# A change to a kernel

A Trainium2 kernel in raw Bass. Each change is traced through the code before it is run; then its result is given, and at the end why.

## The inputs

The reference program's inputs, by name, type and shape:

~~~text
x: float32 [2, 1024, 256]
ctx_1024: float32 [2, 77, 256]
L0_attn_Wq: float32 [256, 256]
L0_attn_bq: float32 [256]
L0_attn_Wk: float32 [256, 256]
L0_attn_bk: float32 [256]
L0_attn_Wv: float32 [256, 256]
L0_attn_bv: float32 [256]
L0_attn_q_scale: float32 [16]
L0_attn_q_bias: float32 [16]
L0_attn_k_scale: float32 [16]
L0_attn_k_bias: float32 [16]
L0_attn_v_scale: float32 [16]
L0_attn_v_bias: float32 [16]
L0_attn_Wo: float32 [256, 256]
L0_attn_bo: float32 [256]
L0_xattn_Wq: float32 [256, 256]
L0_xattn_bq: float32 [256]
L0_xattn_Wk: float32 [256, 256]
L0_xattn_bk: float32 [256]
L0_xattn_Wv: float32 [256, 256]
L0_xattn_bv: float32 [256]
L0_xattn_Wo: float32 [256, 256]
L0_xattn_bo: float32 [256]
L0_ffn_router_w: float32 [8, 256]
L0_ffn_router_b: float32 [8]
L0_ffn_expert_w: float32 [8, 256, 256]
L0_ffn_expert_b: float32 [8, 256]
L1_attn_qkv_w: float32 [256, 768]
L1_attn_qkv_b: float32 [768]
L1_attn_out_w: float32 [256, 256]
L1_attn_out_b: float32 [256]
L1_xattn_Wq: float32 [256, 256]
L1_xattn_bq: float32 [256]
L1_xattn_Wk: float32 [256, 256]
L1_xattn_bk: float32 [256]
L1_xattn_Wv: float32 [256, 256]
L1_xattn_bv: float32 [256]
L1_xattn_gamma: float32 [256]
L1_xattn_beta: float32 [256]
L1_ffn_Wr: float32 [256, 8]
L1_ffn_br: float32 [8]
L1_ffn_W1: float32 [8, 256, 1024]
L1_ffn_b1: float32 [8, 1024]
L1_ffn_W2: float32 [8, 1024, 256]
L1_ffn_b2: float32 [8, 256]
~~~

## The kernel

This version passes the check below. Parts that the changes do not touch are left out, as marked.

~~~python
from contextlib import ExitStack
import concourse.bass as bass
from concourse import mybir
F32 = mybir.dt.float32
BF16 = mybir.dt.bfloat16
I32 = mybir.dt.int32
U32 = mybir.dt.uint32
ALU = mybir.AluOpType
ACT = mybir.ActivationFunctionType
AX = mybir.AxisListType
P = 128
B, S, D = 2, 1024, 256
KD = D // P
NH, HD = 16, 16
T = B * S // P
TB = T // B
C = 77
E, F = 8, 1024
KF = F // P
BANK = 512
G = 4
NG = NH // G
NU = B * NG
SLOT = 32
# ... lines 25 to 28 left out
KS = NSLOT * HD
# ... lines 30 to 32 left out
SCALE = HD ** -0.5
# ... lines 34 to 40 left out
class Region:
    def __init__(self, arena, size):
        self.arena, self.size, self.at = arena, size, 0
    def f32(self, n):
        a = self.at
        self.at += n
        assert self.at <= self.size, (self.at, self.size)
        return self.arena[:, a:a + n]
    def bf16(self, n):
        return self.f32((n + 1) // 2).bitcast(BF16)
def fills(causal):
    out = []
    for i in range(TB):
        keys = (i + 1) * P if causal else S
        for k in range(0, keys, BANK):
            out.append((i, k // BANK, min(BANK, keys - k)))
    return out
def build(nc, a, out):
# ... lines 59 to 65 stand in the diff
            return sems[name]
        SIZE = 53200
        arena = ctx.enter_context(nc.sbuf_tensor("arena", [P, SIZE], F32))
        PS = ctx.enter_context(nc.psum_tensor("banks", [P, 8, BANK], F32))
        R = Region(arena, SIZE)
        def scratch(name, shape, dt=F32):
            return nc.dram_tensor(name, shape, dt, kind="Internal").ap()
        parts_dram = [scratch(f"parts{l}", [2, NPART, B * D, S], BF16) for l in range(2)]
        v_dram = [scratch(f"v{l}", [NU, P, TB, G * SLOT]) for l in range(2)]
        xs_dram = [scratch(f"sorted{l}", [NS * P, D]) for l in range(2)]
# ... lines 76 to 79 left out
        hT = R.f32(KD * B * S).rearrange("p (k n) -> p k n", k=KD)
        ident = R.f32(P)
# ... lines 82 to 94 left out
        wr = [R.f32(KD * E).rearrange("p (k e) -> p k e", k=KD) for _ in range(2)]
        br = [R.f32(E) for _ in range(2)]
        base_mark = R.at
# ... lines 98 to 101 left out
        ln_scale = R.f32(3 * HD).rearrange("p (s d) -> p s d", s=3)
        ln_bias = R.f32(3 * HD).rearrange("p (s d) -> p s d", s=3)
# ... lines 104 to 112 left out
        kblk = [R.f32(B * KD * 8 * C).rearrange("p (b k j c) -> p b k j c", b=B, k=KD, j=8) for _ in range(2)]
        xv = [R.f32(B * NH * SLOT).rearrange("p (b h s) -> p b h s", b=B, h=NH) for _ in range(2)]
        work_mark = R.at
        PW = NPART * 4 * S // 2
        KST_AT = work_mark + PW
        PROB_AT = work_mark + 2 * PW
# ... lines 119 to 125 left out
        def prepare(block):
            R.at = SIZE - ZW - P
# ... lines 128 to 130 left out
            def _(sp):
                def load(dst, src, name):
                    sp.dma_start(dst, src).then_inc(sem(name), 16)
                for b in range(B):
                    for t in range(0, TB, 4):
                        load(x[:, b * TB + t:b * TB + t + 4, :],
                             a["x"][b].rearrange("(t p) d -> p t d", p=P)[:, t:t + 4, :], "x_in")
# ... lines 138 to 144 left out
                load(w_out[0], a["L0_attn_Wo"].rearrange("(k p) n -> p k n", p=P), "w_in")
                load(b_out[0], a["L0_attn_bo"].partition_broadcast(P), "w_in")
                load(xb_out, a["L0_xattn_bo"].partition_broadcast(P), "w_in")
                for k in range(4):
                    load(b_qk1[:, k:k + 1], a["L1_attn_qkv_b"][k * P:(k + 1) * P].unsqueeze(1), "w_in")
                load(w_out[1], a["L1_attn_out_w"].rearrange("(k p) n -> p k n", p=P), "w_in")
                load(b_out[1], a["L1_attn_out_b"].partition_broadcast(P), "w_in")
                load(gamma, a["L1_xattn_gamma"].partition_broadcast(P), "w_in")
                load(beta, a["L1_xattn_beta"].partition_broadcast(P), "w_in")
                load(wr[1], a["L1_ffn_Wr"].rearrange("(k p) e -> p k e", p=P), "w_in")
                load(br[0], a["L0_ffn_router_b"].partition_broadcast(P), "w_in")
                load(br[1], a["L1_ffn_br"].partition_broadcast(P), "w_in")
                sp.wait_ge(sem("zeroed"), 1)
                for l in range(2):
                    rows = xs_dram[l].rearrange("(p r) d -> p (r d)", p=P)
                    for n0 in range(0, NS * D, ZW):
                        w = min(ZW, NS * D - n0)
                        sp.dma_start(rows[:, n0:n0 + w], zero_tile[:, 0:w]).then_inc(sem("xs_clear"), 16)
            @block.gpsimd
            def _(pool):
                pool.memset(zero_tile, 0.0).then_inc(sem("zeroed"), 1)
                pool.memset(tmp, 0.0).then_inc(sem("const"), 1)
                pool.memset(onesf, 1.0).then_inc(sem("const"), 1)
                pool.memset(onesb, 1.0).then_inc(sem("const"), 1)
                pool.memset(hmask, 1.0).then_inc(sem("const"), 1)
                for l in range(2):
                    pool.memset(xv[l][:, :, :, 0:HD], 0.0).then_inc(sem("const"), 1)
                    pool.memset(xv[l][:, :, :, HD:SLOT], 1.0).then_inc(sem("const"), 1)
                pool.iota(count, pattern=[[1, 32]], base=0, channel_multiplier=0,
                          allow_small_or_imprecise_dtypes=True).then_inc(sem("const"), 1)
                pool.iota(order, pattern=[[-1, E]], base=E, channel_multiplier=0,
                          allow_small_or_imprecise_dtypes=True).then_inc(sem("const"), 1)
                pool.wait_ge(sem("const"), 10)
                pool.affine_select(out=ident, in_=tmp, compare_op=ALU.not_equal, fill=1.0, base=0,
                                   pattern=[[-1, P]], channel_multiplier=1).then_inc(sem("const"), 1)
                pool.affine_select(out=hmask, in_=hmask, compare_op=ALU.is_ge, fill=0.0, base=0,
                                   pattern=[[-HD, 8]], channel_multiplier=1).then_inc(sem("const"), 1)
                pool.affine_select(out=upper, in_=onesb, compare_op=ALU.is_gt, fill=0.0, base=0,
                                   pattern=[[1, P]], channel_multiplier=-1).then_inc(sem("const"), 1)
                pool.affine_select(out=future, in_=tmp, compare_op=ALU.is_ge, fill=MASKED, base=0,
                                   pattern=[[-1, P]], channel_multiplier=1).then_inc(sem("const"), 1)
                pool.affine_select(out=futureT, in_=tmp, compare_op=ALU.is_ge, fill=MASKED, base=0,
                                   pattern=[[1, P]], channel_multiplier=-1).then_inc(sem("const"), 1)
                pool.wait_ge(sem("const"), 15)
                pool.affine_select(out=hmask, in_=hmask, compare_op=ALU.is_ge, fill=0.0, base=HD - 1,
                                   pattern=[[HD, 8]], channel_multiplier=-1).then_inc(sem("const"), 1)
                pool.tensor_copy(identb, ident).then_inc(sem("const"), 1)
        def centre(block):
            @block.vector
            def _(dve):
                dve.wait_ge(sem("w0_in"), W0_IN)
                flat = w_qkv[0].rearrange("p k (h d) -> p (k h) d", d=HD)
                dve.tensor_reduce(cmean, flat, AX.X, ALU.add).then_inc(sem("centre"), 1)
                dve.wait_ge(sem("centre"), 1)
                dve.tensor_scalar(cmean, cmean, 1.0 / HD, None, ALU.mult).then_inc(sem("centre"), 1)
                dve.wait_ge(sem("centre"), 2)
                dve.tensor_tensor(flat, flat, cmean.unsqueeze(2).to_broadcast([P, 9 * NH, HD]),
                                  ALU.subtract).then_inc(sem("centre"), 1)
        def prepare_cross(block):
            H = Region(h.rearrange("p t d -> p (t d)"), T * D)
            W = Region(w_qkv[1].rearrange("p k n -> p (k n)"), 3 * 3 * D)
            R.at = SMALL_AT
# ... lines 207 to 216 left out
            def _(sp):
# ... lines 218 to 220 left out
                for (n, _), dst in zip(xw_names, xw_raw):
                    load(dst, a[n].rearrange("(k p) n -> p k n", p=P), "xw_in")
                load(ctx_raw[0:C], a["ctx_1024"].rearrange("b c d -> c b d"), "xw_in")
                load(wr_raw[0:E], a["L0_ffn_router_w"], "xw_in")
                for l in range(2):
                    for dst, n in ((xq_b[l], "bq"), (xk_b[l], "bk")):
                        for k in range(KD):
                            load(dst[:, k:k + 1], a[f"L{l}_xattn_{n}"][k * P:(k + 1) * P].unsqueeze(1), "xw_in")
                    load(xv_b[l][0:C], a[f"L{l}_xattn_bv"].partition_broadcast(C), "xw_in")
            def turn():
                @block.tensor
# ... lines 232 to 238 stand in the diff
                        for ko in range(KD):
                            for ki in range(KD):
                                mm = pe.transpose(PS[:, n % 2, (ki * KD + ko) * P:(ki * KD + ko + 1) * P],
                                                  xw_raw[n][:, ko, ki * P:(ki + 1) * P], ident)
                        mm.then_inc(sem("xwT_ps"), 1)
                    for b in range(B):
                        for k in range(KD):
                            mm = pe.transpose(PS[:, 2, (k * B + b) * C:(k * B + b + 1) * C],
                                              ctx_raw[0:C, b, k * P:(k + 1) * P], ident[0:C, 0:C])
                    for k in range(KD):
                        mm = pe.transpose(PS[:, 2, BANK - (2 - k) * E:BANK - (1 - k) * E], wr_raw[0:E, k * P:(k + 1) * P], ident[0:E, 0:E])
# ... lines 250 to 255 stand in the diff
                            if n >= 2:
                                pe.wait_ge(sem("kt"), n - 1)
                            for k in range(KD):
                                mm = pe.matmul(PS[:, 3 + n % 2, 0:B * C], xw_t[2 * l][:, k, half * P:(half + 1) * P],
                                               ctxT[:, k, :], start=(k == 0), stop=(k == KD - 1))
                            mm.then_inc(sem("kt_ps"), 1)
                            n += 1
                    n = 0
                    for l in range(2):
                        for b in range(B):
# ... lines 266 to 273 left out
                def _(dve):
                    dve.wait_ge(sem("xs_clear"), XS_CLEAR)
                    dve.wait_ge(sem("const"), CONST)
# ... lines 277 to 286 left out
                    dve.tensor_copy(wr[0], PS[:, 2, BANK - KD * E:BANK].rearrange("p (k e) -> p k e", k=KD)).then_inc(sem("wr"), 1)
                    dve.tensor_copy(ctxT, PS[:, 2, 0:KD * B * C].rearrange("p (k n) -> p k n", k=KD)).then_inc(sem("ctxT"), 1)
                    n = 0
                    for l in range(2):
                        for half in range(KD):
                            dve.wait_ge(sem("kt_ps"), n + 1)
                            if n:
                                dve.wait_ge(sem("kblk"), n * B)
# ... lines 295 to 297 left out
                            for b in range(B):
                                dve.tensor_tensor(kblk[l][:, b, half], kt_raw[:, 0, b * C:(b + 1) * C].unsqueeze(1).to_broadcast([P, 8, C]),
                                                  hmask.unsqueeze(2).to_broadcast([P, 8, C]), ALU.mult).then_inc(sem("kblk"), 1)
                            n += 1
                    n = 0
                    for l in range(2):
                        for b in range(B):
                            dve.wait_ge(sem("vx_ps"), n + 1)
                            if n:
                                dve.wait_ge(sem("xv"), n)
                            dst = xv[l][0:C, b, :, 0:HD]
                            dve.tensor_tensor(vx_raw[0:C], PS[0:C, 5 + n % 2, 0:D], xv_b[l][0:C], ALU.add).then_inc(sem("vx"), 1)
                            dve.wait_ge(sem("vx"), n + 1)
                            if l == 1:
                                dve.tensor_tensor(vx_mask[0:C], vx_raw[0:C], vx_raw[0:C], ALU.is_equal).then_inc(sem("vxm"), 1)
                                dve.wait_ge(sem("vxm"), b + 1)
                                dve.copy_predicated(dst, vx_mask[0:C].rearrange("p (h d) -> p h d", h=NH),
                                                    vx_raw[0:C].rearrange("p (h d) -> p h d", h=NH)).then_inc(sem("xv"), 1)
                            else:
                                dve.tensor_copy(dst, vx_raw[0:C].rearrange("p (h d) -> p h d", h=NH)).then_inc(sem("xv"), 1)
# ... lines 318 to 323 stand in the diff
        def ln(block, s, x_sem, x_val, stats_due=True, router=None, banks=(4, 5, 6, 7)):
            NBT = len(banks)
            @block.vector
            def _(dve):
                if stats_due:
                    dve.wait_ge(sem(x_sem), x_val)
                    for t in range(T):
                        dve.bn_stats(stats[:, t, :], x[:, t, :]).then_inc(sem(s + "_st"), 1)
                for t in range(T):
                    dve.wait_ge(sem(s + "_st"), t + 1)
                    dve.bn_aggr(mv[:, t, :], stats[:, t, :]).then_inc(sem(s + "_mv"), 1)
                dve.wait_ge(sem(s + "_mv"), T)
                dve.tensor_scalar(std, mv[:, :, 1], LN_EPS, None, ALU.add).then_inc(sem(s + "_var"), 1)
                dve.wait_ge(sem(s + "_std"), 1)
                dve.reciprocal(rstd, std).then_inc(sem(s + "_rstd"), 1)
                dve.wait_ge(sem(s + "_rstd"), 1)
# ... lines 340 to 345 stand in the diff
                act.activation(std, std, ACT.Sqrt).then_inc(sem(s + "_std"), 1)
                for t in range(T):
                    act.wait_ge(sem(s + "_tr"), t + 1)
                    act.copy(hT[:, :, t * P:(t + 1) * P],
# ... lines 350 to 362 stand in the diff
                    pe.wait_ge(sem("wr"), 1)
                for t in range(T):
                    pe.wait_ge(sem(s + "_h"), t + 1)
                    if t >= NBT:
                        pe.wait_ge(sem(s + "_hT"), t - NBT + 1)
# ... lines 368 to 377 stand in the diff
                pool.wait_ge(sem(s + "_h"), T)
                pool.wait_ge(sem(wsem), wval)
                pool.tensor_tensor(x, x, bias.unsqueeze(1).to_broadcast([P, T, D]), ALU.add).then_inc(sem(s + "_xb"), 1)
        def split_chunks(s, u_bufs, source, dest):
            def act_part(act, i):
                if i < 16:
                    views, ready, val = source(i)
                    act.wait_ge(sem(ready), val)
                    if i >= 3:
                        act.wait_ge(sem(s + "_s3"), i - 2)
                    for at, ps, bias, scale in views:
                        act.activation(u_bufs[i % 3][at], ps, ACT.Identity, bias=bias, scale=scale).then_inc(sem(s + "_u"), 1)
                    for at, ps, bias, scale in views:
                        act.activation(dest(i, 0)[at], ps, ACT.Identity, bias=bias, scale=scale).then_inc(sem(s + "_s1"), 1)
                if i >= 1 and i - 1 < 16:
                    act.wait_ge(sem(s + "_r1"), i)
                    src = u_bufs[(i - 1) % 3]
                    act.activation(dest(i - 1, 1), src, ACT.Identity).then_inc(sem(s + "_s2"), 1)
            def second_rest(pool, i):
                if i < 16:
                    pool.wait_ge(sem(s + "_s1"), (i + 1) * len(source(i)[0]))
                    pool.tensor_tensor(u_bufs[i % 3], u_bufs[i % 3], dest(i, 0), ALU.subtract).then_inc(sem(s + "_r1"), 1)
            def third_rest(eng, i):
                if i >= 1 and i - 1 < 16:
                    eng.wait_ge(sem(s + "_s2"), i)
                    eng.wait_ge(sem(s + "_r1"), i)
                    eng.tensor_tensor(dest(i - 1, 2), u_bufs[(i - 1) % 3], dest(i - 1, 1), ALU.subtract).then_inc(sem(s + "_s3"), 1)
            return act_part, second_rest, third_rest
        def store_parts(sp, s, l, b, parts):
            sp.wait_ge(sem(s + "_s3"), 8 * (b + 1))
# ... lines 408 to 414 left out
        def parts_buffers():
            R.at = work_mark
            first = R.bf16(NPART * 4 * S)
            R.at = PROB_AT
            second = R.bf16(NPART * 4 * S)
            return [p.rearrange("p (n c t) -> p n c t", n=NPART, c=4) for p in (first, second)]
        def stack_buffers():
            R.at = work_mark
            qst = [R.bf16(G * S).rearrange("p (j t) -> p j t", j=G) for _ in range(NST)]
            kst = [R.bf16(G * S).rearrange("p (j t) -> p j t", j=G) for _ in range(NST)]
            spare = hT.rearrange("p k n -> p (k n)")
# ... lines 426 to 429 left out
        def load_unit(sp, l, u):
            r = u % NST
            qst, kst, vst, _ = stack_buffers()
            for slot in range(NSLOT):
                for st, qk, part in ((qst, 0, QUERY_PARTS[slot]), (kst, 1, KEY_PARTS[slot])):
                    sp.dma_start(st[r][slot * HD:(slot + 1) * HD],
                                 parts_dram[l][qk, part].rearrange("(u j d) t -> u d j t", j=G, d=HD)[u]
# ... lines 437 to 463 left out
        def qkv0(block):
# ... lines 465 to 467 left out
            ub = [R.f32(BANK) for _ in range(3)]
            K = Region(arena, PROB_AT)
            K.at = KST_AT
# ... lines 471 to 485 left out
            def _(pe):
                pe.wait_ge(sem(s + "_lnb"), 4)
                for n in range(4):
                    mm = pe.transpose(PS[:, 4, n * P:(n + 1) * P], ln_rep[:, n * P:(n + 1) * P], ident)
                mm.then_inc(sem(s + "_lnt"), 1)
            @block.vector
            def _(dve):
                dve.wait_ge(sem("w0_in"), W0_IN)
                for n, src in enumerate((ln_scale[:, 0], ln_scale[:, 1], ln_bias[:, 0], ln_bias[:, 1])):
                    dve.tensor_copy(ln_rep[:, n * P:(n + 1) * P].rearrange("p (j d) -> p j d", d=HD),
                                    src.unsqueeze(1).to_broadcast([P, 8, HD])).then_inc(sem(s + "_lnb"), 1)
# ... lines 497 to 499 left out
            def _(pe):
                pe.wait_ge(sem("centre"), 3)
                for i in range(T + 4):
                    if i < T:
# ... lines 504 to 507 left out
                        for n0, nw in ((0, BANK), (BANK, 3 * D - BANK)):
                            for k in range(KD):
                                mm = pe.matmul(PS[:, b0 + n0 // BANK, 0:nw], hT[:, k, i * P:(i + 1) * P],
                                               w_qkv[0][:, k, n0:n0 + nw], start=(k == 0), stop=(k == KD - 1))
                        mm.then_inc(sem(s + "_ps"), 1)
                    if i >= 4:
# ... lines 514 to 517 left out
                        for c in range(4):
                            mm = pe.transpose(PS[:, 4 + t % 2, c * P:(c + 1) * P], cb[t % 4][:, c * P:(c + 1) * P], ident)
                        mm.then_inc(sem(s + "_tr"), 1)
            @block.vector
            def _(dve):
                dve.wait_ge(sem("centre"), 3)
                for i in range(T + 2):
# ... lines 525 to 532 left out
                    if 1 <= i <= T:
                        t = i - 1
                        dve.wait_ge(sem(s + "_sq"), t + 1)
                        dve.tensor_reduce(ss[t % 4], sq[t % 2].rearrange("p (h d) -> p h d", d=HD), AX.X,
                                          ALU.add).then_inc(sem(s + "_ss"), 1)
                        dve.wait_ge(sem(s + "_ss"), t + 1)
                        dve.tensor_scalar(ss[t % 4], ss[t % 4], 1.0 / HD, L0_EPS, ALU.mult, ALU.add).then_inc(sem(s + "_var"), 1)
                    if i >= 2:
                        t = i - 2
                        dve.wait_ge(sem(s + "_std"), t + 1)
                        dve.reciprocal(ss[t % 4], ss[t % 4]).then_inc(sem(s + "_rs"), 1)
                        dve.wait_ge(sem(s + "_rs"), t + 1)
                        c48 = cb[t % 4].rearrange("p (h d) -> p h d", d=HD)
                        dve.tensor_tensor(c48, c48, ss[t % 4].unsqueeze(2).to_broadcast([P, 3 * NH, HD]),
# ... lines 547 to 562 left out
            def _(pool):
                for v in vt:
                    pool.memset(v[:, :, HD:SLOT], 1.0).then_inc(sem(s + "_vpad"), 1)
                def values(t):
                    v = cb[t % 4].rearrange("p (s h d) -> p s h d", s=3, d=HD)[:, 2]
                    pool.wait_ge(sem(s + "_n"), t + 1)
                    pool.tensor_tensor(v, v, ln_scale[:, 2].unsqueeze(1).to_broadcast([P, NH, HD]), ALU.mult).then_inc(sem(s + "_n2"), 1)
# ... lines 570 to 574 left out
                    pool.tensor_tensor(vt[t % 2][:, :, 0:HD], v, ln_bias[:, 2].unsqueeze(1).to_broadcast([P, NH, HD]),
# ... lines 576 to 585 left out
        def qkv1(block):
            s = "q1"
            parts = parts_buffers()
            u_bufs = [R.f32(BANK) for _ in range(3)]
# ... lines 590 to 596 left out
            def dest(i, n):
                b, m, half = where(i)
                return parts[b][:, n, m, half * BANK:(half + 1) * BANK]
            act_split, second_rest, third_rest = split_chunks(s, u_bufs, source, dest)
            @block.tensor
            def _(pe):
                pe.wait_ge(sem("w1_in"), W1_IN)
                pe.wait_ge(sem("ln3_hT"), T)
                for i in range(16):
# ... lines 606 to 608 left out
                    for k in range(KD):
                        mm = pe.matmul(PS[:, 4 + i % 2, :], w_qkv[1][:, k, m * P:(m + 1) * P],
                                       hT[:, k, b * S + half * BANK:b * S + (half + 1) * BANK],
# ... lines 612 to 615 left out
                    for k in range(KD):
                        mm = pe.matmul(PS[:, 6 + i % 2, 0:D], hT[:, k, i * P:(i + 1) * P], w_qkv[1][:, k, 2 * D:3 * D],
# ... lines 618 to 620 left out
            def _(act):
                act.wait_ge(sem("w_in"), W_IN)
# ... lines 623 to 625 left out
            def _(pool):
                pool.wait_ge(sem("e0_x"), T)
                for v in vt:
                    pool.memset(v[:, :, HD:SLOT], 1.0).then_inc(sem(s + "_vpad"), 1)
# ... lines 630 to 632 left out
            def _(dve):
                dve.wait_ge(sem("w1_in"), W1_IN)
                for t in range(T + 1):
# ... lines 636 to 643 left out
                    dve.tensor_tensor(vt[t % 2][:, :, 0:HD], PS[:, 6 + t % 2, 0:D].rearrange("p (h d) -> p h d", d=HD),
                                      w_qkv[1][:, 2, 2 * D:3 * D].rearrange("p (h d) -> p h d", d=HD),
# ... lines 646 to 649 left out
        def attention(block, l, causal):
# ... lines 651 to 653 left out
            R.at = SMALL_AT + 1024
# ... lines 655 to 659 left out
            rs = R.f32(TB * G).rearrange("p (t j) -> p t j", t=TB)
# ... lines 661 to 667 left out
            for kt in range(TB):
                lo = kt * P if causal else 0
                for j in range(G):
                    for c0 in range(0, S, BANK):
                        if c0 + BANK > lo:
                            items.append((kt, j, max(lo, c0), c0 + BANK))
# ... lines 674 to 678 left out
            def pv_width(kt, bank):
                return 4 * min(BANK, max(0, (bank + 1) * BANK - (kt * P if causal else 0)))
            WORK = sum(c1 - c0 for _, _, c0, c1 in items) + BANK + sum(pv_width(kt, 0) + pv_width(kt, 1) for kt in range(TB - 1))
# ... lines 682 to 685 left out
            def _(sp):
# ... lines 687 to 696 left out
                if l == 0:
                    sp.wait_ge(sem("xv"), 2 * B)
                    sp.dma_start(w_qkv[1][:, 0:KD, :], a["L1_attn_qkv_w"].rearrange("(k p) n -> p k n", p=P)).then_inc(sem("w1_in"), 16)
                    sp.dma_start(w_qkv[1][:, 2, :], a["L1_attn_qkv_b"].partition_broadcast(P)).then_inc(sem("w1_in"), 16)
            @block.tensor
            def _(pe):
# ... lines 703 to 706 left out
                def pass1(u, f):
# ... lines 708 to 712 left out
                    if f < NF:
                        j, i, kb, w = unit_fills[f]
                        diag = causal and kb == i * P // BANK
                        mm = pe.matmul(PS[:, f % NBK, 0:w], qst[r][0:KS, j, i * P:(i + 1) * P],
                                       kst[r][0:KS, j, kb * BANK:kb * BANK + w], start=True, stop=not diag)
# ... lines 718 to 735 left out
                def pv(u, kt, bank):
                    r = u[1] % NST
                    lo = kt * P if causal else 0
                    c0, c1 = max(lo, bank * BANK), (bank + 1) * BANK
                    if c0 < c1:
# ... lines 741 to 743 left out
                        lastk = TB - 1 if not causal or bank == 1 else BANK // P - 1
# ... lines 745 to 749 left out
                def turn_output(u):
                    pe.wait_ge(sem(s + "_o"), count(u, 1, 2))
                    for t in range(TB):
                        mm = pe.transpose(opsum[:, t * P:(t + 1) * P], osb[:, t * P:(t + 1) * P], ident)
                    mm.then_inc(sem(s + "_ot"), 1)
                pe.wait_ge(sem("const"), CONST)
# ... lines 756 to 759 left out
                def unit(u, units_left=2):
# ... lines 761 to 766 left out
                    at, past = 0, 0
                    def first_pass(columns):
                        nonlocal at, past
                        while at < min(1, (past + columns / 2) / WORK) * len(queue):
                            pass1(*queue[at])
                            at += 1
                        past += columns
                    for n, (kt, j, c0, c1) in enumerate(items):
# ... lines 775 to 778 left out
                        if kt == 0 and begun == size // 2:
                            first_pass(BANK)
# ... lines 781 to 794 left out
            def _(act):
                if l == 0:
                    act.wait_ge(sem("xv"), 2 * B)
# ... lines 798 to 808 left out
                                act.nop().then_inc(sem(s + "_o"), 1)
                            else:
                                copy_out(u - 1)
                def copy_out(u):
                    act.wait_ge(sem(s + "_pv"), (u + 1) * TB)
                    act.wait_ge(sem(s + "_ot"), u + 1)
                    act.copy(osb, opsum).then_inc(sem(s + "_o"), 1)
                unit(0, first=True)
                with act.Fori(1, NU) as u:
                    unit(u)
# ... lines 819 to 825 stand in the diff
                    for r in range(2):
                        pool.wait_ge(sem(f"q0_vst{r}"), 16 * T // 2)
                for r in range(NST):
                    pool.memset(kst[r][KS:KM].rearrange("p j t -> p (j t)"), 1.0).then_inc(sem(s + "_ones"), 1)
            @block.vector
            def _(dve):
                def reduce(u, f):
                    j, i, kb, w = unit_fills[f]
                    dve.wait_ge(sem(s + "_fill"), u * RING + f + 1)
                    dve.tensor_reduce(m2[:, j, i, kb:kb + 1], PS[:, f % NBK, 0:w], AX.X, ALU.max).then_inc(sem(s + "_red"), 1)
# ... lines 836 to 849 left out
                def normalize(u, pair, half):
                    o = opsum.rearrange("p (t j s) -> p t j s", t=TB, j=G)
                    dve.wait_ge(sem(s + "_ot"), u + 2)
                    dve.reciprocal(rs, o[:, :, :, HD]).then_inc(sem(s + "_rs"), 1)
                    dve.wait_ge(sem(s + "_rs"), u + 1)
# ... lines 855 to 857 left out
                    dve.tensor_tensor(dst, o[:, :, :, 0:HD],
                                      rs.unsqueeze(3).to_broadcast([P, TB, G, HD]), ALU.mult).then_inc(sem(s + "_n"), 1)
# ... lines 860 to 867 left out
                def unit(u, pair=None, half=None, before_last=False):
                    for f in range(AHEAD, NF):
                        reduce(u + 1, f)
                        if f == OUT_FILL and pair is not None:
# ... lines 872 to 884 left out
        def project(block, l):
            s, at, lns, next_ln = f"p{l}", f"a{l}", ("ln0", "ln3")[l], ("ln1", "ln4")[l]
            R.at = work_mark
# ... lines 888 to 890 left out
            def _(pe):
                pe.wait_ge(sem("w_in"), W_IN)
                pe.wait_ge(sem(at + "_n"), NU + 1)
                def turn(t):
                    if t >= 2:
                        pe.wait_ge(sem(s + "_ct"), t - 1)
                    for k in range(KD):
                        mm = pe.transpose(PS[:, t % 2, k * P:(k + 1) * P], blocks[:, t // TB, k, t % TB, :], ident)
                    mm.then_inc(sem(s + "_ctp"), 1)
                turn(0)
                for t in range(T):
# ... lines 902 to 904 left out
                    if t >= 2:
                        pe.wait_ge(sem(s + "_x"), t - 1)
# ... lines 907 to 918 left out
            def _(dve):
                dve.wait_ge(sem(lns + "_xb"), 1)
                for t in range(T):
                    dve.wait_ge(sem(s + "_y"), t + 1)
                    dve.tensor_tensor(x[:, t, :], x[:, t, :], PS[:, 2 + t % 2, 0:D], ALU.add).then_inc(sem(s + "_x"), 1)
                    if t:
                        row_stats(dve, next_ln, t - 1, s + "_x")
                row_stats(dve, next_ln, T - 1, s + "_x")
        def cross(block, l, top):
            s, lns = f"x{l}", ("ln1", "ln4")[l]
            R.at = work_mark
# ... lines 930 to 933 left out
            left = [R.f32(NH * C).rearrange("p (h c) -> p h c", h=NH) for _ in range(2)] if top else None
            m8 = [R.f32(NH * 8 * 4).rearrange("p (r h e) -> p r h e", r=4, h=NH) for _ in range(2)]
            rs = [R.f32(NH) for _ in range(2)]
# ... lines 937 to 940 left out
            if l == 1:
                z_dram = scratch("z", [B, NH, TB, P, HD])
# ... lines 943 to 946 left out
            NLAG = 2 if top else 3
# ... lines 948 to 964 left out
            def _(pe):
                pe.wait_ge(sem(lns + "_hT"), T)
                pe.wait_ge(sem("kblk"), 4 * B)
                pe.wait_ge(sem("xv"), 2 * B)
                def query(t, r):
# ... lines 970 to 973 left out
                    for half in range(KD):
                        for k in range(KD):
                            mm = pe.matmul(PS[:, QB, half * P:(half + 1) * P], xwqT[l][:, k, half * P:(half + 1) * P],
                                           hT[:, k, t * P:(t + 1) * P], start=(k == 0), stop=(k == KD - 1))
                    mm.then_inc(sem(s + "_q"), 1)
                def scores(t, r, b):
# ... lines 980 to 982 left out
                    for h0, hn, bank, col in GROUPS:
                        kb = kblk[l][:, b, h0 // 8, h0 % 8:h0 % 8 + hn, :]
# ... lines 985 to 987 left out
                def turn_weights(t, r, c):
# ... lines 989 to 992 left out
                    for j in range(4):
                        mm = pe.transpose(PS[0:C, WB + c % 2, j * P:(j + 1) * P], ex[r][:, c * 4 + j, :], ident)
                    mm.then_inc(sem(s + "_wtp"), 1)
                def context(t, r, b):
# ... lines 997 to 999 left out
                    for g in range(NG):
                        for j in range(G):
                            mm = pe.matmul(PS[SLOT * j:SLOT * (j + 1), OB, g * P:(g + 1) * P], xv[l][0:C, b, g * G + j, :],
                                           wT[r][0:C, g * G + j, :], start=True, stop=True)
                    mm.then_inc(sem(s + "_op"), 1)
                def turn_context(t, r):
# ... lines 1006 to 1008 left out
                    for g in range(NG):
                        mm = pe.transpose(PS[:, TB7, g * P:(g + 1) * P], ot[r][:, g, :], ident)
                    mm.then_inc(sem(s + "_otp"), 1)
                def output(t, r):
# ... lines 1013 to 1017 left out
                    for k in range(KD):
                        mm = pe.transpose(PS[:, QB, k * P:(k + 1) * P], cx[r][:, k * P:(k + 1) * P], ident)
# ... lines 1020 to 1042 left out
            def _(act):
# ... lines 1044 to 1054 left out
                def body(act, t, r):
                    o = 1 - r
                    if top and inside(t - 1):
# ... lines 1058 to 1064 left out
                    if top and inside(t + 1):
# ... lines 1066 to 1075 left out
                    if inside(t):
                        act.wait_ge(sem(s + "_d"), t + 1)
                        act.activation(ex[r], ex[r], ACT.Exp, scale=SCALE if top else 1.0).then_inc(sem(s + "_e"), 1)
# ... lines 1079 to 1090 left out
            def _(pool):
                def less_max(dst, src, r):
                    return pool.tensor_tensor(dst, src, m8[r][:, 0, :, 0:1].to_broadcast([P, NH, C]), ALU.subtract)
                def body(pool, t, r):
                    o = 1 - r
                    if top and inside(t - 1):
# ... lines 1097 to 1101 left out
                    if inside(t):
                        pool.wait_ge(sem(s + "_m"), (t + 1) * (NH if top else 1))
# ... lines 1104 to 1108 left out
                if l == 1:
                    pool.wait_ge(sem("w_in"), W_IN)
                    pool.wait_ge(sem(lns + "_h"), T)
                each(body)(pool)
            @block.vector
            def _(dve):
                if l == 0:
                    dve.wait_ge(sem("ln1_xb"), 1)
                else:
                    dve.wait_ge(sem(lns + "_h"), T)
# ... lines 1119 to 1137 left out
                                              imm_value=LOWEST).then_inc(sem(f"{s}_k{k}" if k < 3 else s + "_topped"), 1)
                def maxima(t, r):
                    dve.wait_ge(sem(s + "_s"), t + 1)
                    if late(t - 1):
                        dve.wait_ge(sem(s + "_d"), t - 1)
                    for c0, bank, nb, w in OUTS:
                        dve.tensor_scalar(sc[r].rearrange("p h c -> p (h c)")[:, c0:c0 + nb * w].rearrange("p (a n) -> p a n", a=nb),
                                          PS[:, bank:bank + nb, 0:w], -3.4028234e38, None, ALU.max).then_inc(sem(s + "_scout"), 1)
                    dve.wait_ge(sem(s + "_scout"), t * 2 + 2)
                    dve.tensor_reduce(m8[r][:, 0, :, 0], sc[r], AX.X, ALU.max).then_inc(sem(s + "_m"), 1)
# ... lines 1148 to 1156 stand in the diff
                            dve.wait_ge(sem(s + "_ctp"), t - 1)
                        else:
                            dve.wait_ge(sem(f"{s}_zst{r}"), (t - r) * 8)
                    dve.tensor_tensor(cx[r].rearrange("p (h d) -> p h d", h=NH), o[:, :, 0:HD],
                                      rs[r].unsqueeze(2).to_broadcast([P, NH, HD]), ALU.mult).then_inc(sem(s + "_n"), 1)
                def body(dve, t, r):
                    o = 1 - r
                    if inside(t):
                        if top:
                            largest(t, r)
# ... lines 1167 to 1170 left out
                    if not top and inside(t):
# ... lines 1172 to 1185 left out
                def norm_rows(b):
# ... lines 1187 to 1193 left out
                    dve.reciprocal(rstd[:, bt], std[:, bt]).then_inc(sem(s + "_rstd2"), 1)
# ... lines 1195 to 1198 left out
                def add_rows(b):
                    dve.wait_ge(sem(s + "_xb"), T)
                    for t in range(b * TB, (b + 1) * TB):
                        dve.wait_ge(sem(s + "_g2"), t + 1)
                        dve.tensor_tensor(x[:, t, :], x[:, t, :], h[:, t, :], ALU.add).then_inc(sem(s + "_x2"), 1)
                        if t % TB:
                            row_stats(dve, "ln5", t - 1, s + "_x2")
                    row_stats(dve, "ln5", (b + 1) * TB - 1, s + "_x2")
# ... lines 1207 to 1242 left out
        def moe(block, l, free_sem, free_val):
            s, lns = f"e{l}", ("ln2", "ln5")[l]
            big = l == 1
            R.at = base_mark if big else work_mark
# ... lines 1247 to 1264 left out
            b1 = hT.rearrange("p k n -> p (k n)").bitcast(BF16)[0:NPART, 0:NB1]
# ... lines 1266 to 1290 left out
            def _(sp):
                sp.wait_ge(sem(free_sem), free_val)
                def load(dst, src):
                    sp.dma_start(dst, src).then_inc(sem(s + "_win"), 16)
                for name, raw_b, _, _, n in bias_names:
                    load(raw_b, a[name].rearrange("(o e) f -> o (e f)", o=1).rearrange("o (p n) -> p (o n)", p=P))
                if big:
                    for e in range(EARLY):
                        load_expert(sp, e)
                else:
                    for e in range(E):
                        load(raw[:, e], a["L0_ffn_expert_w"][e].rearrange("(k p) n -> p k n", p=P))
                sp.wait_ge(sem(s + "_bparts"), len(bias_names) * NPART)
                for (_, _, parts, _, n), rows in zip(bias_names, bias_rows):
# ... lines 1305 to 1311 stand in the diff
            @block.tensor
            def _(pe):
                pe.wait_ge(sem(s + "_win"), WIN)
                pe.wait_ge(sem(s + "_oh"), 1)
                oh2 = ohb.rearrange("p t e -> p (t e)")
                pe.matmul(PS[:, 6, 0:T * E], upper, oh2, start=True, stop=True)
                pe.matmul(PS[:, 7, 0:T * E], onesb, oh2, start=True, stop=True).then_inc(sem(s + "_rank"), 1)
                if not big:
                    for e in range(E):
                        if e >= 2:
                            pe.wait_ge(sem(s + "_weT"), e - 1)
                        for ko in range(KD):
                            for ki in range(KD):
                                mm = pe.transpose(PS[:, 4 + e % 2, (ki * KD + ko) * P:(ki * KD + ko + 1) * P],
                                                  raw[:, e, ko, ki * P:(ki + 1) * P], ident)
# ... lines 1327 to 1338 left out
            def _(dve):
                n = [0, 0]
                def link(ins):
                    n[0] += 1
                    ins.then_inc(sem(s + "_chain"), 1)
                    dve.wait_ge(sem(s + "_chain"), n[0])
                dve.wait_ge(sem(s + "_win"), WIN)
                for _, raw_b, parts, _, _ in bias_names:
                    for i in range(NPART):
                        ins = dve.tensor_copy(parts[i], raw_b)
                        ins.then_inc(sem(s + "_bparts"), 1)
                        n[1] += 1
# ... lines 1351 to 1357 stand in the diff
                link(dve.tensor_reduce(m1, lg, AX.X, ALU.max))
                m1b = m1.unsqueeze(2).to_broadcast(te)
                dve.tensor_tensor(ta, lg, m1b, ALU.subtract).then_inc(sem(s + "_ld"), 1)
                link(dve.tensor_tensor(oh, lg, m1b, ALU.is_equal))
                link(dve.tensor_tensor(lg, oh, order.unsqueeze(1).to_broadcast(te), ALU.mult))
                link(dve.tensor_reduce(posf, lg, AX.X, ALU.max))
                link(dve.tensor_tensor(oh, lg, posf.unsqueeze(2).to_broadcast(te), ALU.is_equal))
                dve.tensor_copy(ohb, oh).then_inc(sem(s + "_oh"), 1)
                dve.wait_ge(sem(s + "_le"), 1)
                link(dve.tensor_reduce(m1, tb, AX.X, ALU.add))
                link(dve.reciprocal(gate, m1))
# ... lines 1369 to 1372 left out
                while d < T:
# ... lines 1374 to 1376 left out
                    cur, nxt = nxt, (tb if nxt is ta else ta)
                    d *= 2
                total = cur[:, T - 1, :]
                link(dve.tensor_scalar(c1, total, 1.0 / P, None, ALU.mult))
# ... lines 1381 to 1385 left out
                while d < E:
# ... lines 1387 to 1389 left out
                    a0, a1 = a1, (c3 if a1 is c2 else c2)
# ... lines 1391 to 1407 left out
            def _(pool):
                pool.wait_ge(sem(s + "_pos"), 1)
                pool.wait_ge(sem("xs_clear"), XS_CLEAR)
                pool.wait_ge(sem(lns + "_h"), T)
# ... lines 1412 to 1421 left out
                for t in range(T):
                    if t >= NY:
                        pool.wait_ge(sem(s + "_x"), t - NY + 1)
# ... lines 1425 to 1475 left out
            def _(pe):
# ... lines 1477 to 1480 left out
                def turn(t, r):
# ... lines 1482 to 1484 left out
                    for k in range(KD):
                        mm = pe.transpose(PS[:, TBANK[r], k * P:(k + 1) * P], xs[r][:, k * P:(k + 1) * P], ident)
                    mm.then_inc(sem(s + "_tp"), 1)
                def hidden(t, r):
# ... lines 1489 to 1493 left out
                    for k in range(KD):
                        for half in range(2):
                            pe.matmul(PS[:, 2 + half, :], xsT[r][:, k, :],
                                      W1[:, bass.ds(e * (KD * F) + k * F + half * BANK, BANK)], start=(k == 0), stop=False)
                    for half in range(2):
                        mm = pe.matmul(PS[:, 2 + half, :], onesb[0:NPART, :], b1[:, bass.ds(e * F + half * BANK, BANK)],
                                       start=False, stop=True)
                    mm.then_inc(sem(s + "_h1p"), 1)
                def turn_hidden(t):
# ... lines 1503 to 1505 left out
                    for k in range(KF):
                        mm = pe.transpose(PS[:, 4 + k // 4, (k % 4) * P:(k % 4 + 1) * P], h1[:, k * P:(k + 1) * P], ident)
# ... lines 1508 to 1556 left out
            def _(dve):
# ... lines 1558 to 1560 left out
                        if late(t):
                            dve.wait_ge(sem(s + "_y"), t)
                        dve.tensor_copy(h1T.rearrange("p (a k) n -> p a (k n)", a=2), PS[:, 4:6, :]).then_inc(sem(s + "_h1T"), 1)
                    if not big and inside(t):
                        dve.wait_ge(sem(s + "_y"), t + 1)
                        if late(t - NTB + 1):
                            dve.wait_ge(sem(f"{s}_yst{r}"), (t - r) * (16 // NTB))
                        dve.tensor_copy(yb[r], PS[:, YBANK[r], 0:D]).then_inc(sem(s + "_yb"), 1)
                each(dve, step)
                for t in range(T):
# ... lines 1571 to 1576 stand in the diff
            centre(block)
            add_bias(block, "ln0", b_out[0], "w_in", W_IN)
            turn_cross = prepare_cross(block)
            qkv0(block)
            turn_cross()
            attention(block, 0, causal=False)
            project(block, 0)
            ln(block, "ln1", "p0_x", T, stats_due=False)
            add_bias(block, "ln1", xb_out, "w_in", W_IN)
            cross(block, 0, top=True)
            ln(block, "ln2", "x0_xd", T, router=0)
            moe(block, 0, "x0_xd", T)
# ... lines 1589 to 1597 stand in the diff
            cross(block, 1, top=False)
            ln(block, "ln5", "x1_x2", T, stats_due=False, router=1)
            moe(block, 1, "x1_x2", T)
            @block.sync
            def _(sp):
                for t in range(T):
                    sp.wait_ge(sem("e1_x"), t + 1)
                    sp.dma_start(out[t // TB, (t % TB) * P:(t % TB + 1) * P, :], x[:, t, :]).then_inc(sem("out"), 16)
                sp.wait_ge(sem("out"), 16 * T)
def kernel(**inputs):
# ... lines 1608 to 1621 left out
~~~

## The check

Each version is built for the chip and then run in the instruction-level simulator with its race detector on. The run must end, and the outputs must be finite and agree with the reference within bounds. A version can fail by a data race, a semaphore race, a deadlock, NaN or inf, wrong values, a read of memory that it has not written, or a refusal by the build. The simulator fills memory that was never written with NaN and refuses most reads of bytes that still belong to an earlier tile.

## Change 1, to the kernel above

~~~diff
--- before.py
+++ after.py
@@ -59,7 +59,7 @@
     ctx = ExitStack()
     with ctx:
         sems = {}
-        KEPT = ("const", "w_in", "w1_in", "xw_in", "kblk", "xv", "wr", "xs_clear", "x_in", "out", "e0_x")
+        KEPT = ("const", "w_in", "w1_in", "xw_in", "kblk", "xv", "wr", "xs_clear", "x_in", "out", "e0_x", "ln3_st")
         def sem(name):
             if name not in sems:
                 sems[name] = nc.alloc_semaphore(name)
@@ -232,7 +232,6 @@
                 def _(pe):
                     pe.wait_ge(sem("const"), CONST)
                     pe.wait_ge(sem("xw_in"), XW_IN)
-                    pe.wait_ge(sem("q0_s1"), 2 * T)
                     for n in range(len(xw_names)):
                         if n >= 2:
                             pe.wait_ge(sem("xwT"), n - 1)
@@ -250,6 +249,7 @@
                     mm.then_inc(sem("ctxT_ps"), 1)
                     pe.wait_ge(sem("ctxT"), 1)
                     pe.wait_ge(sem("xwT"), len(xw_names))
+                    pe.wait_ge(sem("q0_s1"), 2 * T)
                     n = 0
                     for l in range(2):
                         for half in range(KD):
@@ -318,6 +318,9 @@
                             n += 1
                     dve.wait_ge(sem("xv"), 2 * B)
             return turn
+        def lgT(l):
+            at = work_mark if l == 0 else base_mark
+            return arena[:, at:at + BANK]
         def row_stats(dve, s, t, x_sem):
             dve.wait_ge(sem(x_sem), t + 1)
             dve.bn_stats(stats[:, t, :], x[:, t, :]).then_inc(sem(s + "_st"), 1)
@@ -340,6 +343,12 @@
                 for t in range(T):
                     dve.tensor_scalar(h[:, t, :], x[:, t, :], mv[:, t, 0:1], rstd[:, t:t + 1], ALU.subtract,
                                       ALU.mult).then_inc(sem(s + "_h"), 1)
+                if router is not None:
+                    for q in range(T // 4):
+                        dve.wait_ge(sem(s + "_lp"), q + 1)
+                        if q:
+                            dve.wait_ge(sem(s + "_lt"), q)
+                        dve.tensor_copy(lgT(router)[0:E], PS[0:E, q % 2, :]).then_inc(sem(s + "_lc"), 1)
             @block.scalar
             def _(act):
                 act.wait_ge(sem(s + "_var"), 1)
@@ -350,13 +359,18 @@
                              PS[:, banks[t % NBT], 0:KD * P].rearrange("p (k n) -> p k n", k=KD)).then_inc(sem(s + "_hT"), 1)
             @block.tensor
             def _(pe):
-                def logits(t):
-                    pe.wait_ge(sem(s + "_hT"), t + 1)
+                def logits(q):
+                    pe.wait_ge(sem(s + "_hT"), 4 * q + 4)
                     for k in range(KD):
-                        mm = pe.matmul(PS[:, 3, t * E:(t + 1) * E], hT[:, k, t * P:(t + 1) * P], wr[router][:, k, :],
+                        mm = pe.matmul(PS[0:E, q % 2, :], wr[router][:, k, :], hT[:, k, q * BANK:(q + 1) * BANK],
                                        start=(k == 0), stop=(k == KD - 1))
-                    if t == T - 1:
-                        mm.then_inc(sem(f"e{router}_lg"), 1)
+                    mm.then_inc(sem(s + "_lp"), 1)
+                def turn_logits(q):
+                    pe.wait_ge(sem(s + "_lc"), q + 1)
+                    for t in range(4 * q, 4 * q + 4):
+                        mm = pe.transpose(PS[:, 3, t * E:(t + 1) * E], lgT(router)[0:E, (t % 4) * P:(t % 4 + 1) * P],
+                                          ident[0:E, 0:E])
+                    mm.then_inc(sem(s + "_lt"), 1)
                 pe.wait_ge(sem("const"), CONST)
                 if router is not None:
                     pe.wait_ge(sem("w_in"), W_IN)
@@ -368,10 +382,13 @@
                     for k in range(KD):
                         mm = pe.transpose(PS[:, banks[t % NBT], k * P:(k + 1) * P], h[:, t, k * P:(k + 1) * P], ident)
                     mm.then_inc(sem(s + "_tr"), 1)
-                    if router is not None and t >= 1:
-                        logits(t - 1)
+                    if router is not None and t >= 4 and t % 4 == 1:
+                        logits(t // 4 - 1)
+                    if router is not None and t >= 4 and t % 4 == 3:
+                        turn_logits(t // 4 - 1)
                 if router is not None:
-                    logits(T - 1)
+                    logits(T // 4 - 1)
+                    turn_logits(T // 4 - 1)
         def add_bias(block, s, bias, wsem, wval):
             @block.gpsimd
             def _(pool):
@@ -819,7 +836,10 @@
                 copy_out(NU - 1)
             @block.gpsimd
             def _(pool):
-                pool.wait_ge(sem(q + ("_s3" if l == 0 else "_r1")), T)
+                if l == 0:
+                    pool.wait_ge(sem("q0_s3"), T)
+                else:
+                    pool.wait_ge(sem("ln3_xb"), 1)
                 if l == 0:
                     pool.wait_ge(sem("q0_tr"), T)
                     pool.wait_ge(sem("q0_ss"), T)
@@ -1148,9 +1168,12 @@
                 def normalize(t, r):
                     o = PS[:, TB7, :].rearrange("p (h s) -> p h s", h=NH)
                     dve.wait_ge(sem(s + "_otp"), t + 1)
-                    dve.tensor_scalar(rs[r], o[:, :, HD], 1e-30, None, ALU.max).then_inc(sem(s + "_sum"), 1)
-                    dve.wait_ge(sem(s + "_sum"), t + 1)
-                    dve.reciprocal(rs[r], rs[r]).then_inc(sem(s + "_rs"), 1)
+                    total = o[:, :, HD]
+                    if not top:
+                        dve.tensor_scalar(rs[r], total, 1e-30, None, ALU.max).then_inc(sem(s + "_sum"), 1)
+                        dve.wait_ge(sem(s + "_sum"), t + 1)
+                        total = rs[r]
+                    dve.reciprocal(rs[r], total).then_inc(sem(s + "_rs"), 1)
                     dve.wait_ge(sem(s + "_rs"), t + 1)
                     if late(t - 1):
                         if l == 0:
@@ -1305,7 +1328,7 @@
                     for i in range(NPART):
                         sp.dma_start(rows[i].rearrange("(p n) -> p n", p=P), parts[i]).then_inc(sem(s + "_bst"), 16)
                 sp.wait_ge(sem(s + "_bst"), 16 * NPART * len(bias_names))
-                sp.wait_ge(sem(s + "_lg"), 1)
+                sp.wait_ge(sem(lns + "_lt"), T // 4)
                 for (_, _, _, dst, n), rows in zip(bias_names, bias_rows):
                     sp.dma_start(dst, rows).then_inc(sem(s + "_brow"), 16)
             WIN = 16 * (2 if big else 1 + E)
@@ -1351,7 +1374,7 @@
                         if i < NPART - 1:
                             dve.wait_ge(sem(s + "_bparts"), n[1])
                             link(dve.tensor_tensor(raw_b, raw_b, parts[i], ALU.subtract))
-                dve.wait_ge(sem(s + "_lg"), 1)
+                dve.wait_ge(sem(lns + "_lt"), T // 4)
                 te = [P, T, E]
                 link(dve.tensor_tensor(lg, PS[:, 3, 0:T * E].rearrange("p (t e) -> p t e", t=T),
                                        br[l].unsqueeze(1).to_broadcast(te), ALU.add))
@@ -1571,6 +1594,10 @@
                     dve.wait_ge(sem(f"{s}_yg{t % NY}"), 16 * (t // NY + 1))
                     dve.scalar_tensor_tensor(out=x[:, t, :], in0=yg[t % NY], scalar=gate[:, t:t + 1], in1=x[:, t, :],
                                              op0=ALU.mult, op1=ALU.add).then_inc(sem(s + "_x"), 1)
+                    if l == 0 and t:
+                        row_stats(dve, "ln3", t - 1, s + "_x")
+                if l == 0:
+                    row_stats(dve, "ln3", T - 1, s + "_x")
         with nc.Block() as block:
             prepare(block)
             ln(block, "ln0", "x_in", 16 * 4, banks=(6, 7))
@@ -1589,9 +1616,9 @@
         nc.clear_and_free_semaphores([sems.pop(n) for n in list(sems) if n not in KEPT])
         nc.all_engine_barrier()
         with nc.Block() as block:
-            ln(block, "ln3", "e0_x", T)
+            ln(block, "ln3", "e0_x", T, stats_due=False)
+            qkv1(block)
             add_bias(block, "ln3", b_out[1], "w_in", W_IN)
-            qkv1(block)
             attention(block, 1, causal=True)
             project(block, 1)
             ln(block, "ln4", "p1_x", T, stats_due=False)
~~~

### Trace

1. The hunks, in order.
 - `KEPT` gains `"ln3_st"`.
 - `turn_cross` on the tensor queue: the `q0_s1` wait moves from before the weight transposes (banks 0, 1, 2) to before the `kt` matmuls (banks 3, 4).
 - New `lgT(l)`: 512 fp32 columns at `work_mark` (l=0) or `base_mark` (l=1).
 - `ln`: router logits are computed transposed into banks 0 and 1, copied by the vector engine (`_lp`, `_lc`), and turned back into bank 3 (`_lt`). `e{l}_lg` goes.
 - Attention, gpsimd: for l=1 the `q1_r1` wait becomes `ln3_xb`.
 - `normalize`: with `top`, no clamp and no `_sum`.
 - `moe`: two waits become `lns + "_lt"` at 4.
 - `moe` 0: `row_stats` for `ln3` runs in the final loop.
 - Second block: `ln3` has `stats_due=False`, and `qkv1` precedes `add_bias`.

2. `ln3_st` lives across the clear. Trip t=1 adds into x[1], then `row_stats(dve, "ln3", 0, "e0_x")` waits `e0_x >= 1`. The last trip covers t=14, and the line after the loop waits `e0_x >= 16` and does t=15, which makes 16 increments. The list comprehension clears only names not in `KEPT`, so `bn_aggr` finds `ln3_st >= t + 1` after the barrier. With `stats_due=False` no second set is counted. The vector engine itself wrote x and waited for all 16 increments, so dropping the `e0_x` wait in `ln3` loses no order. Old readers of `stats` are `ln2`'s `bn_aggr`s, covered by `dve.wait_ge(sem(s + "_mv"), T)`.

3. Does the early transpose overwrite banks still being read? `qkv0` matmuls fill pairs from `b0`, and its transposes use 4 and 5. The act engine's `_s1` reads the transposed chunks in 4 and 5. The moved transposes write banks 0, 1 and 2. Readers of the `qkv0` projection must be done before normalisation, and the tensor queue's last `cb` transposes (t=15, at i=19) read the normalised `cb`; their waits at lines 514 to 517 are left out. The `kt` matmuls on banks 3 and 4 and the `vx` ones on 5 and 6 still come after `q0_s1 >= 32`.

4. Could the move make the vector engine write SBUF that `_s1` still uses? Its copies of `xw_t` and `ctxT` go to regions whose lines are left out. `q0_s1` never covered the later `_s2` and `_s3` uses of `ub`, so those buffers cannot have been protected by it alone. Data whose last read is by `_s1`, such as the turned scale and bias, would depend on it; its place is not printed. No printed line shows an overlap. A cycle is absent too: the `cb` transposes that `_s1` needs precede these instructions in the tensor queue.

5. Router shapes. `wr[router][:, k, :]` is [128, 8] stationary and `hT[:, k, q*512:(q+1)*512]` is 512 moving columns, so the output is [8, 512] fp32, exactly one 2 KiB bank. `start` at k=0 opens the group and k=1 closes it. The transpose takes [8, 128] with `ident[0:E, 0:E]` into 8 columns of bank 3; for t=15 these are columns 120 to 127. Nothing accumulates in bank 3, so flag clearing by later transposes harms no sum. The vector copy reads PSUM and writes SBUF on partitions 0 to 7, which is legal.

6. Order on the tensor queue by t: logits(0) at 5, turn(0) at 7, logits(1) at 9, turn(1) at 11, logits(2) at 13, turn(2) at 15, then logits(3), turn(3). `logits(0)` waits `_hT >= 4`, met by transposes 0 to 3 already issued; `logits(3)` waits 16.
 Is bank 0 rewritten before its copy? logits(2) follows turn(0), which waited `_lc >= 1`. Logits(3) on bank 1 follows turn(2), which waited `_lc >= 3`. Neither can collide.
 Is `lgT` rewritten before the transposes have read it? Copy q waits `_lt >= q`; q=1 needs turn(0) complete. The matmul increment sits on the last transpose, and the Trainium skill on the tensor engine says matmuls complete in program order.

7. Deadlock check. The vector engine issues all 16 `_h` writes before its first copy, so the transposes do not depend on `_lc`. turn(0) at t=7 holds transposes 8 onward until copy 0, which needs only `_lp >= 1`. The last copy waits `_lp >= 4` and `_lt >= 3`, both earlier on the tensor queue. It finishes.

8. Banks 0, 1 and 3 against earlier users: `ln2`'s h follows `x0_xd >= 16` and `ln5`'s follows all `x1_x2`, which close the cross blocks. Bank 3 is read by `moe` only after `_lt >= 4`. Names match: `lns` is ln2/ln5 and `ln` increments `s + "_lt"` with that s. `b1` loads over `hT` wait for `_lt`, later than the last `hT` read. No printed wait on `_lg` remains.

9. Does `lgT` overlap `moe` buffers? `moe` sets `R.at` to the same mark, and its sync queue starts loads after `free_sem` alone, while `ln` is still running. So the first 512 columns allocated must not be a DMA target or written early. Four [P, T, E] buffers (`lg`, `oh`, `ta`, `tb`) take 4 × 128 = 512 columns, and the vector engine writes them only after its `_lt` wait; but the allocations, lines 1247 to 1264, are left out. If `raw` or a bias buffer came first this would be a race. This cannot be settled from the printed text. Old cross users of those columns come before the x updates that precede `_h`.

10. `qkv1` before `add_bias`: the gpsimd queue does the `_r1` work, then adds the bias to x after `ln3_h >= 16`, then waits `ln3_xb`. The `_r1` chain needs act and tensor work that does not wait on `ln3_xb`; `project` waits for it later. Is `ln3_xb` as strong as `_r1 >= 16`? The Trainium skill on GPSIMD says consecutive instructions are no barrier between cores, but an instruction completes when all eight are done, and each core takes its share in sequence. The bias add follows every `_r1`, so its completion covers them. The l=0 branch keeps `q0_s3`.

11. `normalize` with `top`: the reciprocal reads one PSUM input at stride SLOT and writes `rs[r]`, then `_rs` is waited for. The softmax subtracts the maximum, so the sum includes exp(0)=1 and cannot be zero. For l=1 the clamp stays. No printed line waits `x0_sum`.

12. Weighing: no fault is established. The riskiest access is the vector write to `lgT`. Against its own transposes it is closed by `dve.wait_ge(sem(s + "_lt"), q)`, and against the router arithmetic by the `moe` wait for `_lt` at 4. The remaining doubt is its neighbours in `moe`'s unseen layout, where a race would come first. The forecast is that the version passes.

Verdict before the run: it passes the check (chance of passing: 77 in 100).

### Result

The version passed the check.

## Why change 1 passed

A near version failed with a data race:

~~~text
RaceCondition: Serialization hazard (Pool instruction with Q7 core 6 writing SBUF partitions 96-111 then Pool instruction with Q7 core 0 writing SBUF partitions 96-111): the earlier instruction is Pool instruction #193 and engine Pool is only synchronized with Pool instructions through #192 when the current instruction issues; two Q7 cores both reading, or both writing, the same 16 SBUF partitions at the same time can corrupt data and hang the Pool engine (seen on trn2 hardware). Make the Pool engine wait for the earlier instruction's completion before it issues the current one.
Earlier instruction:
[cut]
~~~

From that version to this one:

~~~diff
--- before.py
+++ after.py
@@ -837,5 +837,8 @@
             @block.gpsimd
             def _(pool):
-                pool.wait_ge(sem(q + ("_s3" if l == 0 else "_r1")), T)
+                if l == 0:
+                    pool.wait_ge(sem("q0_s3"), T)
+                else:
+                    pool.wait_ge(sem("ln3_xb"), 1)
                 if l == 0:
                     pool.wait_ge(sem("q0_tr"), T)
~~~

The riskiest place is the gpsimd queue of attention 1. The change moves `qkv1(block)` ahead of `add_bias(block, "ln3", ...)`. The last Pool work before attention is now the bias add into `x`, on all partitions; before, it was `qkv1`'s subtractions, counted by `_r1`.

Attention then issues `pool.memset(kst[r][KS:KM]...)`. The near version waited there for `q + "_r1"` at 16. That count ends before the bias add, so nothing held the memset back. The message fits: Pool is synchronized through #192, likely the last `_r1` subtraction, and the earlier instruction is #193, likely the bias add. Its core 6 writes partitions 96-111. The later instruction, likely the memset, has core 0 on the same partitions. Cores count from the start partition, so it starts at 96, which is likely `KS`.

`pool.wait_ge(sem("ln3_xb"), 1)` now waits for the bias add itself, so the memset cannot overlap it.

The kernel before the change also waited for `_r1`. There the bias add came before the subtractions, so that wait covered it.

The rule comes from the message: two Q7 cores may not both write the same 16 partitions at once, even at different bytes. The message reports the hazard on trn2 hardware; this kernel on a chip is not run.

The trace in hindsight. Step 10 comes nearest: it reads the new Pool order and `ln3_xb` correctly. But it asks only whether `ln3_xb` still covers `_r1`. It does not ask why `_r1` had become too weak, does not look at the memset that follows, and does not map its cores from the start partition. Step 12 therefore names the `lgT` write as riskiest, while the near run shows that the Pool memset was.

Steps 3, 4 and 9 rested on left-out lines: bank waits, `prepare_cross` regions and `moe`'s layout. The pass shows that the checker found no fault in any of them in that run; it does not print the layout or settle the chip.

To carry over. When a reorder puts a different Pool instruction last before another Pool write, check that the wait between them counts that last instruction. Map both instructions' Q7 cores from their start partitions, even when their bytes differ.
